# A change to a kernel

A Trainium2 kernel in raw Bass. Each change is traced through the code before it is run; then its result is given, and at the end why.

## The inputs

From the reference program:

~~~python
kernel_name = 'mk_conv_seq_d2_conv_nchw1024_r2_ce673d'
~~~

The reference program's inputs, by name, type and shape:

~~~text
x: float32 [32, 512, 14, 14]
L0_conv_w1: float32 [128, 512, 1, 1]
L0_conv_b1: float32 [128]
L0_conv_g1: float32 [128]
L0_conv_be1: float32 [128]
L0_conv_w2: float32 [128, 128, 3, 3]
L0_conv_b2: float32 [128]
L0_conv_g2: float32 [128]
L0_conv_be2: float32 [128]
L0_conv_w3: float32 [512, 128, 1, 1]
L0_conv_b3: float32 [512]
L0_conv_g3: float32 [512]
L0_conv_be3: float32 [512]
L0_conv_residual_scale: float32 [1]
L1_conv_w1: float32 [128, 512, 1, 1]
L1_conv_w2: float32 [128, 128, 3, 3]
L1_conv_w3: float32 [512, 128, 1, 1]
L1_conv_bias1b: float32 [1]
L1_conv_bias2a: float32 [1]
L1_conv_bias2b: float32 [1]
L1_conv_bias3a: float32 [1]
L1_conv_bias3b: float32 [1]
L1_conv_rscale: float32 [1]
L1_conv_rbias: float32 [1]
~~~

## The kernel

This version passes the check below. Parts that the changes do not touch are left out, as marked.

~~~python
from contextlib import ExitStack
import concourse.bass as bass
from concourse import mybir
F32 = mybir.dt.float32
F32R = mybir.dt.float32r
ALU = mybir.AluOpType
ACT = mybir.ActivationFunctionType
P = 128
IMAGES, CHANNELS, H, W = 32, 512, 14, 14
CT = CHANNELS // P
GI = 2
G = IMAGES // GI
N = GI * H * W
TAPS = 9
W1, W2, W3 = 0, CT, CT + TAPS
WT = CT + TAPS + CT
W12 = CT + TAPS
BANK = 512
BANKS = 8
EPS = 1e-5
TINY = 1e-30
XQ = 4
XS = 4
B1, G1, BE1, B2, G2, BE2, B3, G3, BE3, NPAR = 0, 1, 2, 3, 4, 5, 6, 10, 14, 18
RES_SCALE, RSCALE, RBIAS, BIAS1B, BIAS2A, BIAS2B, BIAS3A, BIAS3B, NSC = 0, 1, 2, 3, 4, 5, 6, 7, 8
def need(engine, sem, value):
    if isinstance(value, int) and value <= 0:
        return
    engine.wait_ge(sem, value)
def build(nc, x_in, w0_in, w1_in, par_in, scal_in, out):
    with ExitStack() as ctx:
# ... lines 32 to 38 left out
        y_at = region(4 * 2 * G * N)
# ... lines 40 to 42 left out
        wl_at = region(4 * WT * P)
        w3_at = region(4 * CT * P)
        t1_at = region(2 * 2 * 4 * N)
        small_at = region(2600)
        def place(name, shape, dtype, offset):
            return nc.alloc_sbuf_tensor_at(name, shape, dtype, offset=offset)
        x = place("x", [P, G, CT, N], F32, x_at)
        y3 = place("y3", [P, 2, G, N], F32, y_at)
        a2 = place("a2", [P, G, N], F32, a_at)
        XB = 4 * CT * N
# ... lines 53 to 56 left out
        stage = place("stage", [P, W12, P], F32, stage_at)
        t2 = [(place(f"t2h_{s}", [P, N], F32R, stage_at + 8 * s * N),
               place(f"t2l_{s}", [P, N], F32R, stage_at + 8 * s * N + 4 * N)) for s in range(2)]
        wh = place("wh", [P, WT, P], F32R, wh_at)
        wl = place("wl", [P, WT, P], F32R, wl_at)
        w3s = place("w3s", [P, CT, P], F32, w3_at)
        t1 = [(place(f"t1h_{s}", [P, N], F32R, t1_at + 2 * s * 4 * N),
               place(f"t1l_{s}", [P, N], F32R, t1_at + (2 * s + 1) * 4 * N)) for s in range(2)]
        def small(name, *shape):
            nonlocal small_at
            n = 1
            for d in shape:
                n *= d
            t = place(name, [P, *shape], F32, small_at)
            small_at += 32 * -(-4 * n // 32)
            return t
        par = small("par", NPAR)
        scal = small("scal", NSC)
        stats = small("stats", 2, G, 6)
        mv = small("mv", 2)
        scale1, shift1 = small("scale1", 1), small("shift1", 1)
        scale2, shift2 = small("scale2", 1), small("shift2", 1)
        scale3, shift3 = small("scale3", CT), small("shift3", CT)
        g3s, be3s = small("g3s", CT), small("be3s", CT)
        one = small("one", 1)
        warm = place("warm", [P, N], mybir.dt.bfloat16, small_at)
        small_at += 32 * -(-2 * N // 32)
        var_eps, std, r0, vrr, gr, mean_off = (small(n, 1) for n in ("var_eps", "std", "r0", "vrr", "gr", "mean_off"))
        half_g = small("half_g", 2 + CT)
        sp = small("sp", 8)
        bias_t1, bias_t2, bias_y = small("bias_t1", 1), small("bias_t2", 1), small("bias_y", 1)
        assert small_at <= at and small_at <= nc.sbuf_usable_end
        ps = ctx.enter_context(nc.psum_tensor("ps", [P, BANKS, BANK], F32))
        def sem(name):
            return ctx.enter_context(nc.semaphore(name))
        x0_loaded = [sem(f"x0_loaded{c}") for c in range(CT)]
        x0h_ready, x0l_ready = sem("x0h_ready"), sem("x0l_ready")
        w03_loaded = sem("w03_loaded")
        mean_ready, a2_scaled, a2b_ready = sem("mean_ready"), sem("a2_scaled"), sem("a2b_ready")
        vector_scaled1 = sem("vector_scaled1")
        one_ready, half_ready, warm_ready = sem("one_ready"), sem("half_ready"), sem("warm_ready")
        xl3_ready, w2h_ready = sem("xl3_ready"), sem("w2h_ready")
        x15h_ready, x15l_ready = sem("x15h_ready"), sem("x15l_ready")
        scaled0, scaled1, x1_first, first_h, first_l = (
            sem(n) for n in ("scaled0", "scaled1", "x1_first", "first_h", "first_l"))
        x1_relu, last_h, last_l, tile2_applied = (sem(n) for n in ("x1_relu", "last_h", "last_l", "tile2_applied"))
        last_sum = sem("last_sum")
        x_loaded = [sem(f"x_loaded{i}") for i in range(XQ)]
        par_loaded, w0_loaded, w0b_loaded, w1_loaded, w1c_loaded = (
            sem(n) for n in ("par_loaded", "w0_loaded", "w0b_loaded", "w1_loaded", "w1c_loaded"))
        out_stored = sem("out_stored")
        dve_done = sem("dve_done")
        pool_done = sem("pool_done")
        sp_ready, sp_exp, sp_log = sem("sp_ready"), sem("sp_exp"), sem("sp_log")
        w1h_ready, w1l_ready, w2_ready, wb1_ready, wb1c_ready = (
            sem(n) for n in ("w1h_ready", "w1l_ready", "w2_ready", "wb1_ready", "wb1c_ready"))
        xh_ready, xl_ready, conv1_done, y1_ready = (sem(n) for n in ("xh_ready", "xl_ready", "conv1_done", "y1_ready"))
        a1_ready, a1l_ready, conv2_done, y2_ready = (sem(n) for n in ("a1_ready", "a1l_ready", "conv2_done", "y2_ready"))
        stats_done = sem("stats_done")
        var_ready, std_ready, bn_ready = sem("var_ready"), sem("std_ready"), sem("bn_ready")
        a2_ready, conv3_done, y3_ready, applied0, added0, added1 = (
            sem(n) for n in ("a2_ready", "conv3_done", "y3_ready", "applied0", "added0", "added1"))
        x1_ready, x1h_ready, x1l_ready, bconv1_done = (sem(n) for n in ("x1_ready", "x1h_ready", "x1l_ready", "bconv1_done"))
        t1h_ready, t1l_ready, bconv2_done = sem("t1h_ready"), sem("t1l_ready"), sem("bconv2_done")
        x1_part, a1h_ready = sem("x1_part"), sem("a1h_ready")
        t2h_ready, t2l_ready, bconv3_done = sem("t2h_ready"), sem("t2l_ready"), sem("bconv3_done")
        sum_ready, y_ready = sem("sum_ready"), sem("y_ready")
        block = ctx.enter_context(nc.Block())
        def rows(ap):
            return ap.rearrange("p (r w) -> p r w", w=GI * W)
        def xg(g):
            return x[:, bass.ds(g, 1), :, :].rearrange("p a c n -> p (a c) n")
        def xt(g, c):
            return x[:, bass.ds(g, 1), c, :].rearrange("p a n -> p (a n)")
        def a2g(g):
            return a2[:, bass.ds(g, 1), :].rearrange("p a n -> p (a n)")
        def y3g(half, g):
            return y3[:, half, bass.ds(g, 1), :].rearrange("p a n -> p (a n)")
        def y3p(half, r):
            return y3[:, half, bass.ds(r * 2, 2), :]
        def xp(r, c):
            return x[:, bass.ds(r * 2, 2), c, :]
        R = G // 2
        SLOTS = BANKS // 2
        VECTOR_PAIRS = tuple(range(3, R, 2))
        SCALAR_PAIRS = tuple(r for r in range(R) if r not in VECTOR_PAIRS)
        @block.sync
        def _(sync):
            def load_x(g, s):
                sync.dma_start(xg(g), x_in[:, bass.ds(g, 1), :, :].rearrange("p a c n -> p (a c) n")).then_inc(x_loaded[s], 16)
            sync.dma_start(stage[:, 0:CT], w0_in[:, 0:CT]).then_inc(w0_loaded, 16)
            for c in range(CT):
                sync.dma_start(x[:, 0, c, :], x_in[:, 0, c, :]).then_inc(x0_loaded[c], 16)
            for g in range(1, XQ):
                load_x(g, g)
            for c in range(CT):
                sync.wait_ge(x0_loaded[c], 16)
            load_x(XQ, 0)
            with sync.Fori(1, G // XQ - 1) as r:
                for s in range(1, XQ + 1):
                    sync.wait_ge(x_loaded[s % XQ], r * 16)
                    load_x(r * XQ + s, s % XQ)
            for s in range(1, XQ):
                sync.wait_ge(x_loaded[s], (G // XQ - 1) * 16)
                load_x(G - XQ + s, s)
            sync.dma_start(stage[:, CT:W12], w0_in[:, CT:W12]).then_inc(w0b_loaded, 16)
            sync.dma_start(w3s[:, :, :], w0_in[:, W3:WT]).then_inc(w03_loaded, 16)
            sync.wait_ge(w1l_ready, 1)
            sync.wait_ge(w2_ready, 1)
            sync.dma_start(stage[:, :, :], w1_in[:, 0:W12]).then_inc(w1_loaded, 16)
            sync.wait_ge(conv3_done, CT * R)
            sync.dma_start(w3s[:, :, :], w1_in[:, W3:WT]).then_inc(w1c_loaded, 16)
            with sync.Fori(0, G - 1) as g:
                sync.wait_ge(y_ready, g + 1)
                sync.dma_start(out[:, bass.ds(g, 1), :, :].rearrange("p a c n -> p (a c) n"), xg(g)).then_inc(out_stored, 16)
            for c in range(CT):
                sync.wait_ge(y_ready, G + c)
                sync.dma_start(out[:, G - 1, c, :], x[:, G - 1, c, :]).then_inc(out_stored, 16)
            sync.wait_ge(out_stored, 16 * (G - 1 + CT))
        @block.gpsimd
        def _(pool):
            def split_low3(g, s):
                pool.wait_ge(xh_ready, g)
                nc.gpsimd.tensor_tensor(xs0[s][1][:, CT - 1, :], xt(g, CT - 1), xs0[s][0][:, CT - 1, :].bitcast(F32), ALU.subtract).then_inc(xl3_ready, 1)
            for s in range(1, XS):
                split_low3(s, s)
            with pool.Fori(1, G // XS - 1) as r:
                for s in range(XS):
                    split_low3(r * XS + s, s)
            for s in range(XS - 1):
                split_low3(G - XS + s, s)
            pool.wait_ge(w2h_ready, 1)
            nc.gpsimd.tensor_tensor(wl[:, W2:W12], stage[:, W2:W12], wh[:, W2:W12].bitcast(F32), ALU.subtract).then_inc(w2_ready, 1)
            pool.wait_ge(w1_loaded, 16)
            pool.wait_ge(conv2_done, G)
            nc.gpsimd.tensor_copy(wh[:, 0:W12], stage[:, :, :]).then_inc(pool_done, 1)
            pool.wait_ge(pool_done, 1)
            nc.gpsimd.tensor_tensor(wl[:, 0:W12], stage[:, :, :], wh[:, 0:W12].bitcast(F32), ALU.subtract).then_inc(wb1_ready, 1)
            with pool.Fori(0, R // 2) as k:
                pool.wait_ge(scaled0, k + 1)
                nc.gpsimd.tensor_tensor(xp(k * 2, 0), xp(k * 2, 0), y3p(0, k * 2), ALU.add).then_inc(added0, 1)
            for r in range(R):
                if r in VECTOR_PAIRS:
                    pool.wait_ge(vector_scaled1, VECTOR_PAIRS.index(r) + 1)
                else:
                    pool.wait_ge(scaled1, SCALAR_PAIRS.index(r) + 1)
                nc.gpsimd.tensor_tensor(xp(r, 1), xp(r, 1), y3p(1, r), ALU.add).then_inc(added1, 1)
            for c in range(3):
                pool.wait_ge(first_h, c + 1)
                nc.gpsimd.tensor_tensor(xs1[0][1][:, c, :], x[:, 0, c, :], xs1[0][0][:, c, :].bitcast(F32), ALU.subtract).then_inc(first_l, 1)
            pool.wait_ge(w1c_loaded, 16)
            nc.gpsimd.tensor_copy(wh[:, W3:WT], w3s[:, :, :]).then_inc(pool_done, 1)
            pool.wait_ge(pool_done, 2)
            nc.gpsimd.tensor_tensor(wl[:, W3:WT], w3s[:, :, :], wh[:, W3:WT].bitcast(F32), ALU.subtract).then_inc(wb1c_ready, 1)
        @block.scalar
        def _(act):
            act.dma_start(par[:, :], par_in).then_inc(par_loaded, 16)
            act.dma_start(scal[:, :], scal_in.rearrange("(a n) -> a n", a=1).to_broadcast([P, NSC])).then_inc(par_loaded, 16)
            act.wait_ge(one_ready, 1)
# ... lines 216 to 218 left out
            def split_high(g, s, r):
                act.wait_ge(x_loaded[s], 16 * (r + (0 if s == 0 else 1)))
                need(act, conv1_done, g - XS + 1)
                nc.scalar.activation(xs0[s][0][:, :, :], xg(g), ACT.Copy).then_inc(xh_ready, 1)
            def evacuate1(g, s):
                act.wait_ge(conv1_done, g + 1)
                nc.scalar.activation(y3g(0, g), ps[:, s, 0:N], ACT.Copy).then_inc(y1_ready, 1)
            for c in range(CT):
                act.wait_ge(x0_loaded[c], 16)
                nc.scalar.activation(xs0[0][0][:, c, :], x[:, 0, c, :], ACT.Copy).then_inc(x0h_ready, 1)
            split_high(1, 1, 0)
            for g in range(XS - 2):
# ... lines 231 to 240 left out
            act.wait_ge(conv1_done, G - XS)
            for c in range(CT):
                nc.scalar.activation(xs0[XS - 1][0][:, c, :], x[:, G - 1, c, :], ACT.Copy).then_inc(x15h_ready, 1)
            for g in range(G - 3, G - 1):
                evacuate1(g, g % XS)
            act.wait_ge(w0b_loaded, 16)
            nc.scalar.activation(wh[:, W2:W12], stage[:, W2:W12], ACT.Copy).then_inc(w2h_ready, 1)
            def square_root(n):
                act.wait_ge(var_ready, n)
                nc.scalar.activation(std[:, :], var_eps[:, :], ACT.Sqrt).then_inc(std_ready, 1)
            square_root(1)
            evacuate1(G - 1, XS - 1)
            act.wait_ge(bn_ready, 1)
            act.wait_ge(y1_ready, G)
            def normalise1(g):
                nc.scalar.activation(y3g(0, g), y3g(0, g), ACT.Relu, bias=shift1[:, 0:1], scale=scale1[:, 0:1]).then_inc(a1_ready, 1)
            def evacuate2(g, s):
                act.wait_ge(conv2_done, g + 1)
                nc.scalar.activation(a2g(g), ps[:, s, 0:N], ACT.Copy).then_inc(y2_ready, 1)
            normalise1(0)
            normalise1(1)
            act.wait_ge(sp_ready, 1)
            nc.scalar.activation(sp[:, 1:2], sp[:, 0:1], ACT.Exp, scale=-1.0).then_inc(sp_exp, 1)
            act.wait_ge(sp_ready, 2)
            nc.scalar.activation(sp[:, 3:4], sp[:, 2:3], ACT.Ln).then_inc(sp_log, 1)
            nc.scalar.activation(std[:, 0:1], one[:, 0:1], ACT.Sqrt)
            evacuate2(0, 0)
            with act.Fori(1, G // 2) as r:
                for s in range(2):
                    normalise1(r * 2 + s)
                    evacuate2(r * 2 + s - 1, (s - 1) % 2)
            square_root(2)
            evacuate2(G - 1, (G - 1) % 2)
            act.wait_ge(bn_ready, 2)
            act.wait_ge(y2_ready, G)
            def normalise2(r):
                a2r = a2[:, bass.ds(r * 2, 2), :]
                nc.scalar.activation(a2r, a2r, ACT.Relu, bias=shift2[:, 0:1], scale=scale2[:, 0:1]).then_inc(a2_ready, 1)
            def evacuate3(tile, r, s):
                act.wait_ge(conv3_done, tile * R + r + 1)
                nc.scalar.activation(y3p(tile % 2, r), ps[:, 2 * s:2 * s + 2, 0:N], ACT.Copy).then_inc(y3_ready, 1)
            def scale_tile(tile, r, done):
                nc.scalar.activation(y3p(tile, r), y3p(tile, r), ACT.Identity,
                                     scale=scale3[:, tile:tile + 1]).then_inc(done, 1)
            normalise2(0)
            normalise2(3)
# ... lines 287 to 307 left out
            def evacuate3_tile3(r):
                act.wait_ge(added1, r + 1)
                evacuate3(3, r, r % SLOTS)
# ... lines 311 to 337 left out
            def second_relu(c):
                nc.scalar.activation(x[:, 1, c, :], x[:, 1, c, :], ACT.Relu, bias=shift3[:, c:c + 1]).then_inc(x1_relu, 1)
            second_relu(0)
            def split_high1(g, s):
                act.wait_ge(x1_ready, g)
                need(act, bconv1_done, g - 1)
                nc.scalar.activation(xs1[s][0][:, :, :], xg(g), ACT.Copy).then_inc(x1h_ready, 1)
            def t1_high(g, s):
                act.wait_ge(bconv1_done, g + 1)
                need(act, bconv2_done, g - 1)
                nc.scalar.activation(t1[s][0][:, :], ps[:, s, 0:N], ACT.Identity, bias=bias_t1[:, 0:1]).then_inc(t1h_ready, 1)
            def t2_high(g, s):
                act.wait_ge(bconv2_done, g + 1)
                need(act, bconv3_done, g - 1)
                nc.scalar.activation(t2[s][0][:, :], ps[:, 2 + s, 0:N], ACT.Identity, bias=bias_t2[:, 0:1]).then_inc(t2h_ready, 1)
            def finish(g):
                act.wait_ge(sum_ready, g + 1)
                nc.scalar.activation(xg(g), xg(g), ACT.Relu, bias=bias_y[:, 0:1]).then_inc(y_ready, 1)
# ... lines 356 to 383 left out
        def _(dve):
            steps = [0]
            def chain(instruction):
                steps[0] += 1
                instruction.then_inc(dve_done, 1)
                dve.wait_ge(dve_done, steps[0])
            nc.vector.memset(warm[:, :], 0.0).then_inc(warm_ready, 1)
            nc.vector.memset(one[:, :], 1.0).then_inc(one_ready, 1)
            dve.wait_ge(w1h_ready, 1)
            nc.vector.tensor_tensor(wl[:, 0:CT], stage[:, 0:CT], wh[:, 0:CT].bitcast(F32), ALU.subtract).then_inc(w1l_ready, 1)
            def split_low(g, s):
                dve.wait_ge(xh_ready, g)
                nc.vector.tensor_tensor(xs0[s][1][:, 0:CT - 1, :], xg(g)[:, 0:CT - 1, :], xs0[s][0][:, 0:CT - 1, :].bitcast(F32),
                                        ALU.subtract).then_inc(xl_ready, 1)
            def gather(half, g, y, ready, count):
                dve.wait_ge(ready, count)
                nc.vector.bn_stats(stats[:, half, bass.ds(g, 1), :].rearrange("p a n -> p (a n)"), y).then_inc(stats_done, 1)
            for c in range(CT):
                dve.wait_ge(x0h_ready, c + 1)
                nc.vector.tensor_tensor(xs0[0][1][:, c, :], x[:, 0, c, :], xs0[0][0][:, c, :].bitcast(F32), ALU.subtract).then_inc(x0l_ready, 1)
            dve.wait_ge(par_loaded, 32)
            for i, c in enumerate((G1, G2)):
                nc.vector.tensor_scalar(half_g[:, i:i + 1], par[:, c:c + 1], -0.5, None, ALU.mult).then_inc(half_ready, 1)
            split_low(1, 1)
            for g in range(XS - 2):
                split_low(g + 2, g + 2)
                gather(0, g, y3g(0, g), y1_ready, g + 1)
            with dve.Fori(1, G // XS - 1) as r:
                for s in range(XS):
                    split_low(r * XS + s, s)
                    gather(0, r * XS + s - 2, y3g(0, r * XS + s - 2), y1_ready, r * XS + s - 1)
            for s in range(XS - 1):
                split_low(G - XS + s, s)
                gather(0, G - XS + s - 2, y3g(0, G - XS + s - 2), y1_ready, G - XS + s - 1)
            for c in range(CT):
                dve.wait_ge(x15h_ready, c + 1)
                nc.vector.tensor_tensor(xs0[XS - 1][1][:, c, :], x[:, G - 1, c, :], xs0[XS - 1][0][:, c, :].bitcast(F32),
                                        ALU.subtract).then_inc(x15l_ready, 1)
            for g in range(G - 3, G - 1):
                gather(0, g, y3g(0, g), y1_ready, g + 1)
            gather(0, G - 1, ps[:, XS - 1, 0:N], conv1_done, G)
            def batch_norm(n, buffer, bias, half_gamma, beta, scale, shift, meanwhile=None):
                meanwhile = meanwhile or (lambda k: None)
                chain(nc.vector.bn_aggr(mv[:, :], stats[:, buffer].rearrange("p g s -> p (g s)")))
                nc.vector.tensor_scalar(var_eps[:, :], mv[:, 1:2], EPS, None, ALU.add).then_inc(var_ready, 1)
                nc.vector.scalar_tensor_tensor(mean_off[:, :], mv[:, 0:1], bias, bias, ALU.add, ALU.subtract).then_inc(mean_ready, 1)
                meanwhile(0)
                meanwhile(1)
                dve.wait_ge(std_ready, n)
                chain(nc.vector.reciprocal(r0[:, :], std[:, :]))
                nc.vector.tensor_tensor(gr[:, :], r0[:, :], half_gamma, ALU.mult)
                last = nc.vector.scalar_tensor_tensor(vrr[:, :], r0[:, :], var_eps[:, :], r0[:, :], ALU.mult, ALU.mult)
                steps[0] += 1
                last.then_inc(dve_done, 1)
                meanwhile(2)
                dve.wait_ge(dve_done, steps[0])
                last = nc.vector.scalar_tensor_tensor(scale, vrr[:, :], -3.0, gr[:, :], ALU.add, ALU.mult)
                steps[0] += 1
                last.then_inc(dve_done, 1)
                meanwhile(3)
                dve.wait_ge(dve_done, steps[0])
                dve.wait_ge(mean_ready, n)
                nc.vector.scalar_tensor_tensor(shift, mean_off[:, :], scale, beta, ALU.mult, ALU.subtract, reverse1=True).then_inc(bn_ready, 1)
                dve.wait_ge(bn_ready, n)
            def col(c, w=1):
                return par[:, c:c + w]
            dve.wait_ge(half_ready, 2)
            dve.wait_ge(stats_done, G)
            batch_norm(1, 0, col(B1), half_g[:, 0:1], col(BE1), scale1[:, :], shift1[:, :])
            def split1(g, s):
                need(dve, conv2_done, g - 1)
                dve.wait_ge(a1_ready, g + 1)
                nc.vector.tensor_scalar(t1[s][0][:, :], y3g(0, g), 1.0, None, ALU.mult).then_inc(a1h_ready, 1)
                dve.wait_ge(a1h_ready, g + 1)
                nc.vector.tensor_tensor(t1[s][1][:, :], y3g(0, g), t1[s][0][:, :].bitcast(F32), ALU.subtract).then_inc(a1l_ready, 1)
            split1(0, 0)
            split1(1, 1)
            s_ = scal[:, RES_SCALE:RES_SCALE + 1]
            nc.vector.scalar_tensor_tensor(sp[:, 0:1], s_, -1.0, s_, ALU.mult, ALU.max).then_inc(sp_ready, 1)
            dve.wait_ge(sp_exp, 1)
            nc.vector.tensor_scalar(sp[:, 2:3], sp[:, 1:2], 1.0, None, ALU.add).then_inc(sp_ready, 1)
            dve.wait_ge(sp_ready, 2)
            chain(nc.vector.tensor_scalar(sp[:, 4:5], sp[:, 2:3], -1.0, TINY, ALU.add, ALU.add))
            chain(nc.vector.reciprocal(sp[:, 5:6], sp[:, 4:5]))
            dve.wait_ge(sp_log, 1)
            chain(nc.vector.scalar_tensor_tensor(sp[:, 6:7], sp[:, 3:4], TINY, sp[:, 5:6], ALU.add, ALU.mult))
            chain(nc.vector.tensor_tensor(sp[:, 4:5], sp[:, 6:7], sp[:, 1:2], ALU.mult))
            chain(nc.vector.scalar_tensor_tensor(sp[:, 7:8], s_, 0.0, sp[:, 4:5], ALU.max, ALU.add))
            nc.vector.tensor_scalar(g3s[:, :], par[:, G3:G3 + CT], sp[:, 7:8], None, ALU.mult)
            chain(nc.vector.tensor_scalar(be3s[:, :], par[:, BE3:BE3 + CT], sp[:, 7:8], None, ALU.mult))
            chain(nc.vector.tensor_scalar(half_g[:, 2:2 + CT], g3s[:, :], -0.5, None, ALU.mult))
            def sc(c):
                return scal[:, c:c + 1]
            nc.vector.tensor_tensor(bias_t1[:, :], sc(BIAS1B), sc(BIAS2A), ALU.add)
            nc.vector.tensor_tensor(bias_t2[:, :], sc(BIAS2B), sc(BIAS3A), ALU.add)
            chain(nc.vector.scalar_tensor_tensor(bias_y[:, :], sc(BIAS3B), sc(RSCALE), sc(RBIAS), ALU.mult, ALU.add))
            gather(0, 0, a2g(0), y2_ready, 1)
            with dve.Fori(1, G // 2) as r:
                for s in range(2):
                    split1(r * 2 + s, s)
                    gather(0, r * 2 + s - 1, a2g(r * 2 + s - 1), y2_ready, r * 2 + s)
            gather(0, G - 1, ps[:, (G - 1) % 2, 0:N], conv2_done, G)
            dve.wait_ge(stats_done, 2 * G)
            batch_norm(2, 0, col(B2), half_g[:, 1:2], col(BE2), scale2[:, :], shift2[:, :])
            def gather3(tile, r, i):
                if i == 0:
                    dve.wait_ge(y3_ready, tile * R + r + 1)
                g = r * 2 + i
                nc.vector.bn_stats(stats[:, tile % 2, bass.ds(g, 1), :].rearrange("p a n -> p (a n)"), y3g(tile % 2, g)).then_inc(stats_done, 1)
            def norm3(tile, meanwhile=None):
                dve.wait_ge(stats_done, (3 + tile) * G)
                batch_norm(3 + tile, tile % 2, col(B3 + tile), half_g[:, 2 + tile:3 + tile], be3s[:, tile:tile + 1],
                           scale3[:, tile:tile + 1], shift3[:, tile:tile + 1], meanwhile)
            def apply(g, c):
                return nc.vector.scalar_tensor_tensor(xt(g, c), y3g(c % 2, g), scale3[:, c:c + 1], xt(g, c), ALU.mult, ALU.add)
            def apply_tile0(r):
                nc.vector.scalar_tensor_tensor(xp(r, 0), y3p(0, r), scale3[:, 0:1], xp(r, 0), ALU.mult, ALU.add).then_inc(applied0, 1)
            for r in (1, 2):
                nc.vector.tensor_scalar(a2[:, 2 * r:2 * r + 2, :], a2[:, 2 * r:2 * r + 2, :], scale2[:, 0:1], shift2[:, 0:1],
                                        ALU.mult, ALU.add).then_inc(a2_scaled, 1)
                dve.wait_ge(a2_scaled, r)
                nc.vector.tensor_scalar(a2[:, 2 * r:2 * r + 2, :], a2[:, 2 * r:2 * r + 2, :], 0.0, None, ALU.max).then_inc(a2b_ready, 1)
            with dve.Fori(0, R // 4) as k:
                for j in range(4):
# ... lines 508 to 530 left out
            def shift_relu(g, c):
                return nc.vector.tensor_scalar(xt(g, c), xt(g, c), shift3[:, c:c + 1], 0.0, ALU.add, ALU.max)
            def block0_sum(g):
                apply(g, 2)
                apply(g, 3).then_inc(x1_part, 1)
                shift_relu(g, 0)
# ... lines 537 to 541 left out
            def split_low1(g, s):
                dve.wait_ge(x1h_ready, g)
                nc.vector.tensor_tensor(xs1[s][1][:, :, :], xg(g), xs1[s][0][:, :, :].bitcast(F32), ALU.subtract).then_inc(x1l_ready, 1)
            def t1_low(g, s):
                dve.wait_ge(t1h_ready, g + 1)
                nc.vector.scalar_tensor_tensor(t1[s][1][:, :], ps[:, s, 0:N], bias_t1[:, 0:1], t1[s][0][:, :].bitcast(F32),
                                               ALU.add, ALU.subtract).then_inc(t1l_ready, 1)
            def t2_low(g, s):
                dve.wait_ge(t2h_ready, g + 1)
                nc.vector.scalar_tensor_tensor(t2[s][1][:, :], ps[:, 2 + s, 0:N], bias_t2[:, 0:1], t2[s][0][:, :].bitcast(F32),
                                               ALU.add, ALU.subtract).then_inc(t2l_ready, 1)
            def add_result(g):
                dve.wait_ge(bconv3_done, g + 1)
                nc.vector.scalar_tensor_tensor(xg(g), ps[:, 4:8, 0:N], scal[:, RSCALE:RSCALE + 1], xg(g),
                                               ALU.mult, ALU.add).then_inc(sum_ready, 1)
# ... lines 557 to 600 left out
        def _(pe):
# ... lines 602 to 606 left out
            def in_image(shift, size):
                return slice(max(-shift, 0), size - max(shift, 0)), slice(max(shift, 0), size - max(-shift, 0))
            def conv_1x1(bank, split):
                return products(bank, [(W1 + c, split[0][:, c, :], split[1][:, c, :]) for c in range(CT)])
            def tap(bank, k, w, v, start, stop):
                (rows_out, rows_in), (cols_out, cols_in) = in_image(k // 3 - 1, H), in_image(GI * (k % 3 - 1), GI * W)
                return nc.tensor.matmul(rows(ps[:, bank, 0:N])[:, rows_out, cols_out], w[:, W2 + k, :], rows(v[:, :])[:, rows_in, cols_in],
                                        start=start, stop=stop)
            TAP_ORDER = sorted(range(TAPS), key=lambda k: k != TAPS // 2)
            def conv_3x3(bank, split):
                h, l = split
                for i, k in enumerate(TAP_ORDER):
                    for j, (w, v) in enumerate(((wh, h), (wh, l), (wl, h))):
                        last = tap(bank, k, w, v, i + j == 0, i == TAPS - 1 and j == 2)
                return last
            def conv_3x3_first(bank, split, high_ready, low_ready):
                pe.wait_ge(high_ready, 1)
                for i, k in enumerate(TAP_ORDER):
                    for w in (wh, wl):
                        tap(bank, k, w, split[0], i == 0 and w is wh, False)
                pe.wait_ge(low_ready, 1)
                for k in TAP_ORDER:
                    last = tap(bank, k, wh, split[1], False, k == TAP_ORDER[-1])
                return last
# ... lines 631 to 635 left out
            def products_1x1_by_tile(bank, split, ready, fill=(0,) * CT, last_high=None):
                for c in range(CT):
                    keep_warm(fill[c], 1)
                    if c == CT - 1 and last_high:
                        pe.wait_ge(*last_high)
                    else:
                        pe.wait_ge(*ready[c])
                    h, l = split[0][:, c, :], split[1][:, c, :]
                    for i, (w, v) in enumerate(((wh, h), (wl, h), (wh, l))):
                        if c == CT - 1 and last_high and i == 2:
                            pe.wait_ge(*ready[c])
                        last = nc.tensor.matmul(ps[:, bank, 0:N], w[:, W1 + c, :], v, start=c + i == 0, stop=c == CT - 1 and i == 2)
                return last
            def keep_warm(count, bank=BANKS - 1):
                for i in range(count):
                    nc.tensor.matmul(ps[:, bank, 0:N], warm[:, 0:P], warm[:, :], start=True, stop=True)
            pe.wait_ge(warm_ready, 1)
            keep_warm(10)
            pe.wait_ge(w1l_ready, 1)
            products_1x1_by_tile(0, xs0[0], [(x0l_ready, c + 1) for c in range(CT)]).then_inc(conv1_done, 1)
            for s in range(1, XS):
# ... lines 657 to 659 left out
                    conv1(r * XS + s, s)
            for s in range(XS - 1):
                conv1(G - XS + s, s)
            pe.wait_ge(y1_ready, G - XS)
            products_1x1_by_tile(XS - 1, xs0[XS - 1], [(x15l_ready, c + 1) for c in range(CT)]).then_inc(conv1_done, 1)
            keep_warm(28)
            def conv2(g, s):
                pe.wait_ge(a1l_ready, g + 1)
                need(pe, y2_ready, g - 1)
                conv_3x3(s, t1[s]).then_inc(conv2_done, 1)
            pe.wait_ge(w2_ready, 1)
            conv_3x3_first(0, t1[0], a1h_ready, a1l_ready).then_inc(conv2_done, 1)
            conv2(1, 1)
            with pe.Fori(1, G // 2) as r:
                for s in range(2):
                    conv2(r * 2 + s, s)
            keep_warm(22)
            def conv3(tile, r, s):
                if tile == 0 and r in (1, 2):
                    pe.wait_ge(a2b_ready, r)
                elif tile == 0:
                    pe.wait_ge(a2_ready, 1 if r == 0 else r - 1)
                need(pe, y3_ready, tile * R + r - SLOTS + 1)
                for i in range(2):
                    last = nc.tensor.matmul(ps[:, 2 * s + i, 0:N], w3s[:, tile, :], a2g(r * 2 + i), start=True, stop=True)
                last.then_inc(conv3_done, 1)
            pe.wait_ge(w03_loaded, 16)
            for s in range(SLOTS):
# ... lines 688 to 698 left out
            def b_conv2(g, s):
                pe.wait_ge(t1l_ready, g + 1)
                need(pe, t2l_ready, g - 1)
                conv_3x3(2 + s, t1[s]).then_inc(bconv2_done, 1)
            def b_conv3(g, s):
                pe.wait_ge(t2l_ready, g + 1)
# ... lines 705 to 726 left out
def kernel(x, L0_conv_w1, L0_conv_b1, L0_conv_g1, L0_conv_be1, L0_conv_w2, L0_conv_b2, L0_conv_g2, L0_conv_be2,
# ... lines 728 to 738 left out
    def columns(*vectors):
        return np.ascontiguousarray(np.concatenate([np.asarray(v).reshape(-1, P).T for v in vectors], axis=1))
# ... lines 741 to 751 left out
    args = [nc.dram_tensor(n, a.shape, mybir.dt.from_np(a.dtype), kind="ExternalInput").ap() for n, a in arrays.items()]
    out = nc.dram_tensor("out_dram", (P, G, CT, N), F32, kind="ExternalOutput").ap()
# ... lines 754 to 758 left out
~~~

## The check

Each version is built for the chip and then run in the instruction-level simulator with its race detector on. The run must end, and the outputs must be finite and agree with the reference within bounds. A version can fail by a data race, a semaphore race, a deadlock, NaN or inf, wrong values, a read of memory that it has not written, or a refusal by the build. The simulator fills memory that was never written with NaN and refuses most reads of bytes that still belong to an earlier tile. The race detector takes semaphore waits and drains, with what follows from them, as order. Queue order serves between TensorE's matmuls and transposes, except in the row-tile case below; on another engine it does not order a compute instruction's write after an earlier compute instruction's read, whatever the distance. It also counts as data races, when nothing orders them, two engines on one PSUM bank and 32-partition quadrant, reads included; two matmuls from different row tiles of one tiling mode into one bank and quadrant; and two Pool instructions in which different Q7 cores both read or both write the same 16 partitions, the cores being counted from each operand's start partition. A wait on an engine's compute instruction covers its earlier compute instructions. Most reads of SBUF or PSUM bytes last written under another tensor's name are refused, padding included.

## Change 1, to the kernel above

~~~diff
--- before.py
+++ after.py
@@ -60,6 +60,12 @@
         wh = place("wh", [P, WT, P], F32R, wh_at)
         wl = place("wl", [P, WT, P], F32R, wl_at)
         w3s = place("w3s", [P, CT, P], F32, w3_at)
+        usum = place("usum", [P, 2, 3, P], F32, wl_at + 4 * (W2 + 6) * P)
+        a1p = place("a1p", [P, 2, H + 2, GI * W], F32, t1_at)
+        VB = 4 * 4 * N
+        vf = [place(f"vf_{b}", [P, 4, N], F32, y_at + 4 * G * N + b * VB) for b in range(2)]
+        vl = [place(f"vl_{b}", [P, 4, N], F32R, y_at + 4 * G * N + b * VB) for b in range(2)]
+        vh = [place(f"vh_{b}", [P, 4, N], F32R, y_at + 4 * G * N + (2 + b) * VB) for b in range(2)]
         t1 = [(place(f"t1h_{s}", [P, N], F32R, t1_at + 2 * s * 4 * N),
                place(f"t1l_{s}", [P, N], F32R, t1_at + (2 * s + 1) * 4 * N)) for s in range(2)]
         def small(name, *shape):
@@ -95,7 +101,7 @@
         mean_ready, a2_scaled, a2b_ready = sem("mean_ready"), sem("a2_scaled"), sem("a2b_ready")
         vector_scaled1 = sem("vector_scaled1")
         one_ready, half_ready, warm_ready = sem("one_ready"), sem("half_ready"), sem("warm_ready")
-        xl3_ready, w2h_ready = sem("xl3_ready"), sem("w2h_ready")
+        xl3_ready = sem("xl3_ready")
         x15h_ready, x15l_ready = sem("x15h_ready"), sem("x15l_ready")
         scaled0, scaled1, x1_first, first_h, first_l = (
             sem(n) for n in ("scaled0", "scaled1", "x1_first", "first_h", "first_l"))
@@ -108,17 +114,20 @@
         dve_done = sem("dve_done")
         pool_done = sem("pool_done")
         sp_ready, sp_exp, sp_log = sem("sp_ready"), sem("sp_exp"), sem("sp_log")
-        w1h_ready, w1l_ready, w2_ready, wb1_ready, wb1c_ready = (
-            sem(n) for n in ("w1h_ready", "w1l_ready", "w2_ready", "wb1_ready", "wb1c_ready"))
+        w1h_ready, w1l_ready, wb1_ready, wb1c_ready = (
+            sem(n) for n in ("w1h_ready", "w1l_ready", "wb1_ready", "wb1c_ready"))
         xh_ready, xl_ready, conv1_done, y1_ready = (sem(n) for n in ("xh_ready", "xl_ready", "conv1_done", "y1_ready"))
-        a1_ready, a1l_ready, conv2_done, y2_ready = (sem(n) for n in ("a1_ready", "a1l_ready", "conv2_done", "y2_ready"))
+        a1_ready, conv2_done = (sem(n) for n in ("a1_ready", "conv2_done"))
         stats_done = sem("stats_done")
         var_ready, std_ready, bn_ready = sem("var_ready"), sem("std_ready"), sem("bn_ready")
         a2_ready, conv3_done, y3_ready, applied0, added0, added1 = (
             sem(n) for n in ("a2_ready", "conv3_done", "y3_ready", "applied0", "added0", "added1"))
         x1_ready, x1h_ready, x1l_ready, bconv1_done = (sem(n) for n in ("x1_ready", "x1h_ready", "x1l_ready", "bconv1_done"))
         t1h_ready, t1l_ready, bconv2_done = sem("t1h_ready"), sem("t1l_ready"), sem("bconv2_done")
-        x1_part, a1h_ready = sem("x1_part"), sem("a1h_ready")
+        x1_part = sem("x1_part")
+        v03_ready, v12_ready, vh_ready, vl_ready = (sem(n) for n in ("v03_ready", "v12_ready", "vh_ready", "vl_ready"))
+        y2a_ready, y2b_ready, y2_ready, pad_ready, usum_ready, uh_ready, ul_pool, ul_ready = (
+            sem(n) for n in ("y2a_ready", "y2b_ready", "y2_ready", "pad_ready", "usum_ready", "uh_ready", "ul_pool", "ul_ready"))
         t2h_ready, t2l_ready, bconv3_done = sem("t2h_ready"), sem("t2l_ready"), sem("bconv3_done")
         sum_ready, y_ready = sem("sum_ready"), sem("y_ready")
         block = ctx.enter_context(nc.Block())
@@ -138,6 +147,16 @@
             return x[:, bass.ds(r * 2, 2), c, :]
         R = G // 2
         SLOTS = BANKS // 2
+        HALF = H // 2
+        RW = GI * W
+        def a1_shifted(shift):
+            return a1p[:, :, shift:shift + H, :].rearrange("p g (j k) w -> p k g j w", k=2)
+        def products4(ap):
+            return ap.rearrange("p k (g j w) -> p k g j w", g=2, j=HALF)
+        def a2_rows(p):
+            return a2[:, 2 * p:2 * p + 2, :].rearrange("p g (j k w) -> p k (g j) w", k=2, w=RW)
+        def by_row(ap):
+            return ap.rearrange("p (j w) -> p j w", w=RW)
         VECTOR_PAIRS = tuple(range(3, R, 2))
         SCALAR_PAIRS = tuple(r for r in range(R) if r not in VECTOR_PAIRS)
         @block.sync
@@ -152,6 +171,7 @@
             for c in range(CT):
                 sync.wait_ge(x0_loaded[c], 16)
             load_x(XQ, 0)
+            sync.dma_start(stage[:, CT:W12], w0_in[:, CT:W12]).then_inc(w0b_loaded, 16)
             with sync.Fori(1, G // XQ - 1) as r:
                 for s in range(1, XQ + 1):
                     sync.wait_ge(x_loaded[s % XQ], r * 16)
@@ -159,10 +179,12 @@
             for s in range(1, XQ):
                 sync.wait_ge(x_loaded[s], (G // XQ - 1) * 16)
                 load_x(G - XQ + s, s)
-            sync.dma_start(stage[:, CT:W12], w0_in[:, CT:W12]).then_inc(w0b_loaded, 16)
             sync.dma_start(w3s[:, :, :], w0_in[:, W3:WT]).then_inc(w03_loaded, 16)
             sync.wait_ge(w1l_ready, 1)
-            sync.wait_ge(w2_ready, 1)
+            sync.wait_ge(uh_ready, 2)
+            sync.wait_ge(usum_ready, 3)
+            sync.wait_ge(ul_pool, 1)
+            sync.wait_ge(ul_ready, 1)
             sync.dma_start(stage[:, :, :], w1_in[:, 0:W12]).then_inc(w1_loaded, 16)
             sync.wait_ge(conv3_done, CT * R)
             sync.dma_start(w3s[:, :, :], w1_in[:, W3:WT]).then_inc(w1c_loaded, 16)
@@ -185,10 +207,17 @@
                     split_low3(r * XS + s, s)
             for s in range(XS - 1):
                 split_low3(G - XS + s, s)
-            pool.wait_ge(w2h_ready, 1)
-            nc.gpsimd.tensor_tensor(wl[:, W2:W12], stage[:, W2:W12], wh[:, W2:W12].bitcast(F32), ALU.subtract).then_inc(w2_ready, 1)
+            pool.wait_ge(uh_ready, 1)
+            nc.gpsimd.tensor_tensor(wl[:, W2:W2 + 3], stage[:, W2:W2 + 3], wh[:, W2:W2 + 3].bitcast(F32), ALU.subtract).then_inc(ul_pool, 1)
+            for p in range(R):
+                b = p % 2
+                pool.wait_ge(a1_ready, p + 1)
+                need(pool, conv2_done, 4 * (p - 1))
+                even, odd = a1_shifted(1)[:, 0], a1_shifted(1)[:, 1]
+                nc.gpsimd.tensor_tensor(products4(vf[b][:, :, :])[:, 2], even, odd, ALU.add).then_inc(v12_ready, 1)
+                nc.gpsimd.tensor_tensor(products4(vf[b][:, :, :])[:, 3], odd, even, ALU.subtract).then_inc(v12_ready, 1)
             pool.wait_ge(w1_loaded, 16)
-            pool.wait_ge(conv2_done, G)
+            pool.wait_ge(conv2_done, 4 * R)
             nc.gpsimd.tensor_copy(wh[:, 0:W12], stage[:, :, :]).then_inc(pool_done, 1)
             pool.wait_ge(pool_done, 1)
             nc.gpsimd.tensor_tensor(wl[:, 0:W12], stage[:, :, :], wh[:, 0:W12].bitcast(F32), ALU.subtract).then_inc(wb1_ready, 1)
@@ -244,7 +273,8 @@
             for g in range(G - 3, G - 1):
                 evacuate1(g, g % XS)
             act.wait_ge(w0b_loaded, 16)
-            nc.scalar.activation(wh[:, W2:W12], stage[:, W2:W12], ACT.Copy).then_inc(w2h_ready, 1)
+            nc.scalar.activation(wh[:, W2:W2 + 3], stage[:, W2:W2 + 3], ACT.Copy).then_inc(uh_ready, 1)
+            nc.scalar.activation(wh[:, W2 + 3:W2 + 6], stage[:, W2 + 6:W12], ACT.Copy, scale=-1.0).then_inc(uh_ready, 1)
             def square_root(n):
                 act.wait_ge(var_ready, n)
                 nc.scalar.activation(std[:, :], var_eps[:, :], ACT.Sqrt).then_inc(std_ready, 1)
@@ -252,27 +282,45 @@
             evacuate1(G - 1, XS - 1)
             act.wait_ge(bn_ready, 1)
             act.wait_ge(y1_ready, G)
-            def normalise1(g):
-                nc.scalar.activation(y3g(0, g), y3g(0, g), ACT.Relu, bias=shift1[:, 0:1], scale=scale1[:, 0:1]).then_inc(a1_ready, 1)
-            def evacuate2(g, s):
-                act.wait_ge(conv2_done, g + 1)
-                nc.scalar.activation(a2g(g), ps[:, s, 0:N], ACT.Copy).then_inc(y2_ready, 1)
+            def normalise1(p):
+                need(act, v03_ready, p)
+                need(act, v12_ready, 2 * p)
+                nc.scalar.activation(a1p[:, :, 1:H + 1, :].rearrange("p g h w -> p g (h w)"), y3p(0, p), ACT.Relu,
+                                     bias=shift1[:, 0:1], scale=scale1[:, 0:1]).then_inc(a1_ready, 1)
+            def v_high(p, k):
+                if k == 0:
+                    act.wait_ge(v03_ready, p + 1)
+                else:
+                    act.wait_ge(v12_ready, 2 * p + 2)
+                nc.scalar.activation(vh[p % 2][:, 2 * k:2 * k + 2, :], vf[p % 2][:, 2 * k:2 * k + 2, :], ACT.Copy).then_inc(vh_ready, 1)
+            def evacuate2(p):
+                act.wait_ge(conv2_done, 4 * p + 2)
+                bank = 4 * (p % 2)
+                nc.scalar.activation(a2_rows(p), ps[:, bank:bank + 2, 0:N].rearrange("p k (j w) -> p k j w", w=RW), ACT.Copy).then_inc(y2a_ready, 1)
+            act.wait_ge(pad_ready, 1)
             normalise1(0)
-            normalise1(1)
-            act.wait_ge(sp_ready, 1)
-            nc.scalar.activation(sp[:, 1:2], sp[:, 0:1], ACT.Exp, scale=-1.0).then_inc(sp_exp, 1)
-            act.wait_ge(sp_ready, 2)
-            nc.scalar.activation(sp[:, 3:4], sp[:, 2:3], ACT.Ln).then_inc(sp_log, 1)
-            nc.scalar.activation(std[:, 0:1], one[:, 0:1], ACT.Sqrt)
-            evacuate2(0, 0)
-            with act.Fori(1, G // 2) as r:
-                for s in range(2):
-                    normalise1(r * 2 + s)
-                    evacuate2(r * 2 + s - 1, (s - 1) % 2)
+            act.wait_ge(usum_ready, 3)
+            nc.scalar.activation(wh[:, W2 + 6:W2 + 12], usum[:, :, :, :].rearrange("p k c n -> p (k c) n"), ACT.Copy, scale=0.5).then_inc(uh_ready, 1)
+            v_high(0, 0)
+            v_high(0, 1)
+            for p in range(R):
+                if p + 1 < R:
+                    normalise1(p + 1)
+                    v_high(p + 1, 0)
+                evacuate2(p)
+                if p + 1 < R:
+                    v_high(p + 1, 1)
+                if p == 0:
+                    act.wait_ge(sp_ready, 1)
+                    nc.scalar.activation(sp[:, 1:2], sp[:, 0:1], ACT.Exp, scale=-1.0).then_inc(sp_exp, 1)
+                if p == 1:
+                    act.wait_ge(sp_ready, 2)
+                    nc.scalar.activation(sp[:, 3:4], sp[:, 2:3], ACT.Ln).then_inc(sp_log, 1)
+                if p == 2:
+                    nc.scalar.activation(std[:, 0:1], one[:, 0:1], ACT.Sqrt)
             square_root(2)
-            evacuate2(G - 1, (G - 1) % 2)
             act.wait_ge(bn_ready, 2)
-            act.wait_ge(y2_ready, G)
+            act.wait_ge(y2_ready, R)
             def normalise2(r):
                 a2r = a2[:, bass.ds(r * 2, 2), :]
                 nc.scalar.activation(a2r, a2r, ACT.Relu, bias=shift2[:, 0:1], scale=scale2[:, 0:1]).then_inc(a2_ready, 1)
@@ -412,7 +460,17 @@
                 for s in range(XS):
                     split_low(r * XS + s, s)
                     gather(0, r * XS + s - 2, y3g(0, r * XS + s - 2), y1_ready, r * XS + s - 1)
+            def transform_weights():
+                dve.wait_ge(w0b_loaded, 16)
+                g0, g1, g2 = (stage[:, W2 + 3 * i:W2 + 3 * i + 3, :] for i in range(3))
+                nc.vector.tensor_tensor(usum[:, 0], g0, g2, ALU.add).then_inc(usum_ready, 1)
+                dve.wait_ge(usum_ready, 1)
+                nc.vector.tensor_tensor(usum[:, 1], usum[:, 0], g1, ALU.subtract).then_inc(usum_ready, 1)
+                dve.wait_ge(usum_ready, 2)
+                nc.vector.tensor_tensor(usum[:, 0], usum[:, 0], g1, ALU.add).then_inc(usum_ready, 1)
             for s in range(XS - 1):
+                if s == 1:
+                    transform_weights()
                 split_low(G - XS + s, s)
                 gather(0, G - XS + s - 2, y3g(0, G - XS + s - 2), y1_ready, G - XS + s - 1)
             for c in range(CT):
@@ -447,42 +505,84 @@
                 dve.wait_ge(bn_ready, n)
             def col(c, w=1):
                 return par[:, c:c + w]
+            nc.vector.memset(a1p[:, :, 0:H + 2:H + 1, :], 0.0).then_inc(pad_ready, 1)
             dve.wait_ge(half_ready, 2)
             dve.wait_ge(stats_done, G)
             batch_norm(1, 0, col(B1), half_g[:, 0:1], col(BE1), scale1[:, :], shift1[:, :])
-            def split1(g, s):
-                need(dve, conv2_done, g - 1)
-                dve.wait_ge(a1_ready, g + 1)
-                nc.vector.tensor_scalar(t1[s][0][:, :], y3g(0, g), 1.0, None, ALU.mult).then_inc(a1h_ready, 1)
-                dve.wait_ge(a1h_ready, g + 1)
-                nc.vector.tensor_tensor(t1[s][1][:, :], y3g(0, g), t1[s][0][:, :].bitcast(F32), ALU.subtract).then_inc(a1l_ready, 1)
-            split1(0, 0)
-            split1(1, 1)
+            def v_outer(p):
+                dve.wait_ge(a1_ready, p + 1)
+                need(dve, conv2_done, 4 * (p - 1))
+                for k in range(2):
+                    last = nc.vector.tensor_tensor(products4(vf[p % 2][:, :, :])[:, k], a1_shifted(0)[:, k], a1_shifted(2)[:, k], ALU.subtract)
+                last.then_inc(v03_ready, 1)
+            def v_low(p, k):
+                dve.wait_ge(vh_ready, 2 * p + k + 1)
+                part = slice(2 * k, 2 * k + 2)
+                nc.vector.tensor_tensor(vl[p % 2][:, part, :], vf[p % 2][:, part, :], vh[p % 2][:, part, :].bitcast(F32),
+                                        ALU.subtract).then_inc(vl_ready, 1)
+            def y2_sum(p):
+                dve.wait_ge(conv2_done, 4 * p + 3)
+                dve.wait_ge(y2a_ready, p + 1)
+                m = by_row(ps[:, 4 * (p % 2) + 2, 0:N])
+                nc.vector.tensor_tensor(a2_rows(p), a2_rows(p), m.unsqueeze(1).broadcast_to([P, 2, 2 * HALF, RW]), ALU.add).then_inc(y2b_ready, 1)
+            def y2_last(p):
+                dve.wait_ge(conv2_done, 4 * p + 4)
+                dve.wait_ge(y2b_ready, p + 1)
+                m = by_row(ps[:, 4 * (p % 2) + 3, 0:N])
+                nc.vector.tensor_tensor(a2_rows(p)[:, 0], a2_rows(p)[:, 0], m, ALU.add)
+                nc.vector.tensor_tensor(a2_rows(p)[:, 1], a2_rows(p)[:, 1], m, ALU.subtract).then_inc(y2_ready, 1)
+            def y2_stats(p):
+                dve.wait_ge(y2_ready, p + 1)
+                for g in (2 * p, 2 * p + 1):
+                    nc.vector.bn_stats(stats[:, 0, g, :], a2[:, g, :]).then_inc(stats_done, 1)
+            dve.wait_ge(uh_ready, 2)
+            nc.vector.scalar_tensor_tensor(wl[:, W2 + 3:W2 + 6], stage[:, W2 + 6:W12], -1.0, wh[:, W2 + 3:W2 + 6].bitcast(F32),
+                                           ALU.mult, ALU.subtract).then_inc(ul_ready, 1)
+            v_outer(0)
+            dve.wait_ge(uh_ready, 3)
+            nc.vector.scalar_tensor_tensor(wl[:, W2 + 6:W2 + 12], usum[:, :, :, :].rearrange("p k c n -> p (k c) n"), 0.5,
+                                           wh[:, W2 + 6:W2 + 12].bitcast(F32), ALU.mult, ALU.subtract).then_inc(ul_ready, 1)
+            v_low(0, 0)
             s_ = scal[:, RES_SCALE:RES_SCALE + 1]
-            nc.vector.scalar_tensor_tensor(sp[:, 0:1], s_, -1.0, s_, ALU.mult, ALU.max).then_inc(sp_ready, 1)
-            dve.wait_ge(sp_exp, 1)
-            nc.vector.tensor_scalar(sp[:, 2:3], sp[:, 1:2], 1.0, None, ALU.add).then_inc(sp_ready, 1)
-            dve.wait_ge(sp_ready, 2)
-            chain(nc.vector.tensor_scalar(sp[:, 4:5], sp[:, 2:3], -1.0, TINY, ALU.add, ALU.add))
-            chain(nc.vector.reciprocal(sp[:, 5:6], sp[:, 4:5]))
-            dve.wait_ge(sp_log, 1)
-            chain(nc.vector.scalar_tensor_tensor(sp[:, 6:7], sp[:, 3:4], TINY, sp[:, 5:6], ALU.add, ALU.mult))
-            chain(nc.vector.tensor_tensor(sp[:, 4:5], sp[:, 6:7], sp[:, 1:2], ALU.mult))
-            chain(nc.vector.scalar_tensor_tensor(sp[:, 7:8], s_, 0.0, sp[:, 4:5], ALU.max, ALU.add))
-            nc.vector.tensor_scalar(g3s[:, :], par[:, G3:G3 + CT], sp[:, 7:8], None, ALU.mult)
-            chain(nc.vector.tensor_scalar(be3s[:, :], par[:, BE3:BE3 + CT], sp[:, 7:8], None, ALU.mult))
-            chain(nc.vector.tensor_scalar(half_g[:, 2:2 + CT], g3s[:, :], -0.5, None, ALU.mult))
+            def softplus_first():
+                nc.vector.scalar_tensor_tensor(sp[:, 0:1], s_, -1.0, s_, ALU.mult, ALU.max).then_inc(sp_ready, 1)
+            def softplus_exp():
+                dve.wait_ge(sp_exp, 1)
+                nc.vector.tensor_scalar(sp[:, 2:3], sp[:, 1:2], 1.0, None, ALU.add).then_inc(sp_ready, 1)
+                dve.wait_ge(sp_ready, 2)
+                chain(nc.vector.tensor_scalar(sp[:, 4:5], sp[:, 2:3], -1.0, TINY, ALU.add, ALU.add))
+                chain(nc.vector.reciprocal(sp[:, 5:6], sp[:, 4:5]))
             def sc(c):
                 return scal[:, c:c + 1]
-            nc.vector.tensor_tensor(bias_t1[:, :], sc(BIAS1B), sc(BIAS2A), ALU.add)
-            nc.vector.tensor_tensor(bias_t2[:, :], sc(BIAS2B), sc(BIAS3A), ALU.add)
-            chain(nc.vector.scalar_tensor_tensor(bias_y[:, :], sc(BIAS3B), sc(RSCALE), sc(RBIAS), ALU.mult, ALU.add))
-            gather(0, 0, a2g(0), y2_ready, 1)
-            with dve.Fori(1, G // 2) as r:
-                for s in range(2):
-                    split1(r * 2 + s, s)
-                    gather(0, r * 2 + s - 1, a2g(r * 2 + s - 1), y2_ready, r * 2 + s)
-            gather(0, G - 1, ps[:, (G - 1) % 2, 0:N], conv2_done, G)
+            def softplus_log():
+                dve.wait_ge(sp_log, 1)
+                chain(nc.vector.scalar_tensor_tensor(sp[:, 6:7], sp[:, 3:4], TINY, sp[:, 5:6], ALU.add, ALU.mult))
+                chain(nc.vector.tensor_tensor(sp[:, 4:5], sp[:, 6:7], sp[:, 1:2], ALU.mult))
+                chain(nc.vector.scalar_tensor_tensor(sp[:, 7:8], s_, 0.0, sp[:, 4:5], ALU.max, ALU.add))
+                nc.vector.tensor_scalar(g3s[:, :], par[:, G3:G3 + CT], sp[:, 7:8], None, ALU.mult)
+                chain(nc.vector.tensor_scalar(be3s[:, :], par[:, BE3:BE3 + CT], sp[:, 7:8], None, ALU.mult))
+                chain(nc.vector.tensor_scalar(half_g[:, 2:2 + CT], g3s[:, :], -0.5, None, ALU.mult))
+                nc.vector.tensor_tensor(bias_t1[:, :], sc(BIAS1B), sc(BIAS2A), ALU.add)
+                nc.vector.tensor_tensor(bias_t2[:, :], sc(BIAS2B), sc(BIAS3A), ALU.add)
+                chain(nc.vector.scalar_tensor_tensor(bias_y[:, :], sc(BIAS3B), sc(RSCALE), sc(RBIAS), ALU.mult, ALU.add))
+            softplus_first()
+            for p in range(R):
+                if p > 0:
+                    y2_last(p - 1)
+                v_low(p, 1)
+                if p + 1 < R:
+                    v_outer(p + 1)
+                if p > 0:
+                    y2_stats(p - 1)
+                if p + 1 < R:
+                    v_low(p + 1, 0)
+                y2_sum(p)
+                if p == 1:
+                    softplus_exp()
+                if p == 2:
+                    softplus_log()
+            y2_last(R - 1)
+            y2_stats(R - 1)
             dve.wait_ge(stats_done, 2 * G)
             batch_norm(2, 0, col(B2), half_g[:, 1:2], col(BE2), scale2[:, :], shift2[:, :])
             def gather3(tile, r, i):
@@ -663,16 +763,40 @@
             pe.wait_ge(y1_ready, G - XS)
             products_1x1_by_tile(XS - 1, xs0[XS - 1], [(x15l_ready, c + 1) for c in range(CT)]).then_inc(conv1_done, 1)
             keep_warm(28)
-            def conv2(g, s):
-                pe.wait_ge(a1l_ready, g + 1)
-                need(pe, y2_ready, g - 1)
-                conv_3x3(s, t1[s]).then_inc(conv2_done, 1)
-            pe.wait_ge(w2_ready, 1)
-            conv_3x3_first(0, t1[0], a1h_ready, a1l_ready).then_inc(conv2_done, 1)
-            conv2(1, 1)
-            with pe.Fori(1, G // 2) as r:
-                for s in range(2):
-                    conv2(r * 2 + s, s)
+            WINDOW = (1, 0, 2)
+            def product(bank, k, dw, w, v, start, stop):
+                cols_out, cols_in = in_image(GI * (dw - 1), RW)
+                return nc.tensor.matmul(by_row(ps[:, bank, 0:N])[:, :, cols_out], w[:, W2 + 3 * k + dw, :], by_row(v[:, k, :])[:, :, cols_in],
+                                        start=start, stop=stop)
+            def conv2(p, k):
+                h, l = vh[p % 2], vl[p % 2]
+                for i, dw in enumerate(WINDOW):
+                    for j, (w, v) in enumerate(((wh, h), (wh, l), (wl, h))):
+                        last = product(4 * (p % 2) + k, k, dw, w, v, i + j == 0, i + j == 4)
+                last.then_inc(conv2_done, 1)
+            pe.wait_ge(ul_pool, 1)
+            pe.wait_ge(ul_ready, 1)
+            pe.wait_ge(vh_ready, 1)
+            for k in range(2):
+                for dw in WINDOW:
+                    for w in (wh, wl):
+                        product(k, k, dw, w, vh[0], dw == 1 and w is wh, False)
+            pe.wait_ge(vl_ready, 1)
+            for k in range(2):
+                for dw in WINDOW:
+                    last = product(k, k, dw, wh, vl[0], False, dw == WINDOW[-1])
+                last.then_inc(conv2_done, 1)
+            for p in range(R):
+                if p > 0:
+                    pe.wait_ge(vl_ready, 2 * p + 1)
+                    need(pe, y2_ready, p - 1)
+                    conv2(p, 0)
+                    conv2(p, 1)
+                else:
+                    pe.wait_ge(ul_ready, 2)
+                pe.wait_ge(vl_ready, 2 * p + 2)
+                conv2(p, 2)
+                conv2(p, 3)
             keep_warm(22)
             def conv3(tile, r, s):
                 if tile == 0 and r in (1, 2):
~~~

### Trace

1. The diff, hunk by hunk.
   - Placements: `usum` over `wl` slots 10..15; `a1p` over `t1`; `vf`/`vl` on the same bytes and `vh`, all in `y3` half 1.
   - Semaphores: `w2h_ready`, `w2_ready`, `a1l_ready`, `a1h_ready` go; the `v03`, `v12`, `vh`, `vl`, `y2a`, `y2b`, `pad`, `usum`, `uh`, `ul` names come.
   - Views: `a1_shifted`, `products4`, `a2_rows`, `by_row`.
   - Sync: the `stage[:, CT:W12]` load moves earlier; new waits stand before the `w1_in` load.
   - Pool: low part of three weight rows, then `v` products 2 and 3 per pair; `conv2_done` target 4R.
   - ACT: weight copies, `normalise1` into `a1p`, `v_high`, `evacuate2` of two banks.
   - DVE: `transform_weights`, pad memset, `v_outer`, `v_low`, `y2_sum`, `y2_last`, `y2_stats`; softplus split up.
   - PE: `product`/`conv2(p, k)` into bank `4 * (p % 2) + k`; `keep_warm(22)` stays as context.

2. Constants: N=392, G=16, R=8, RW=28, HALF=7. `vf` is 4*4*392 = 6272 bytes; four such blocks make 25088 = 4*G*N, exactly `y3` half 1. `a1p` takes 2*16*28*4 = 3584 bytes against 6272 at `t1_at`. `usum` is six slots of `wl`, 10..15, below WT=17. No bytes are added. `region` and the `xs0` placement are partly left out, so the exact aliasing of `xs0` is not seen.

3. Is the algebra right? `v_outer` gives d0-d2 for k=0 and d1-d3 for k=1; Pool gives d1+d2 and d2-d1. The weights are g0, -g2 (`scale=-1.0`), (g0+g1+g2)/2 and (g0-g1+g2)/2. The even row needs m0+m2+m3, the odd one m1+m2-m3. `y2_sum` adds bank k=2 to both; `y2_last` adds k=3 to `[:, 0]` and subtracts it from `[:, 1]`. It matches.

4. Shapes. `a2_rows(p)`: g stride 392 and j stride 56 merge, since 7*56=392, giving [P,2,14,28]. The PSUM view is also [P,2,14,28]. DVE takes one PSUM tensor per instruction, which the Trainium skill's PSUM page allows. Pool operands are all SBUF. The column window for dw=0 is 2:28 out and 0:26 in; dw=1 comes first with full width and `start`, so every column is started. `stop` falls at i+j=4, the last product.

5. Weights. The usum chain waits for `usum_ready` 1 and 2 between dependent instructions. ACT reads `usum` after `usum_ready` 3. DVE overwrites it in place as `wl` after `uh_ready` 3, so the ACT read has ended. PE waits for `ul_pool` 1, `ul_ready` 1, later `ul_ready` 2, each behind the matching `uh_ready`. The removed `w2_ready` wait on sync guarded the stage readers; these are now ACT (`uh_ready` 2), DVE (`usum_ready` 3, `ul_ready` 1) and Pool (`ul_pool` 1), all named before `stage` is reloaded. The early load touches only slots 4..12, while conv1 splits read 0..3.

6. `a1p` reuse. `normalise1(1)` needs `v03_ready` 1 and `v12_ready` 2; `normalise1(7)` needs 7 and 14. Both readers of the previous pair are covered. The pads are written once, and `pad_ready` reaches DVE's read through ACT and `a1_ready`.

7. `vf`/`vh`/`vl` reuse. Pair p=2 uses buffer 0 again: DVE and Pool need `conv2_done` 4, all of pair 0. For p=7 they need 24, all pairs through 5. ACT's `vh` write waits on `v03_ready` or `v12_ready`, which stand behind that same wait. `vl` over `vf` is written after `vh_ready` 2p+k+1, so ACT has read `vf`, and PE reads under the name `vl`. Closed.

8. Does the new order deadlock? First trip: ACT emits a1 1, uh 3; DVE v03 1; ACT vh 1, Pool v12 2, ACT vh 2. ACT p=0: `normalise1(1)`, then `v_high(1, 0)` waits for v03 2; DVE gets there after `v_low(0, 1)` with vh 2. `evacuate2(0)` needs `conv2_done` 2, which PE gives after vl 1. Middle, p=1: ACT waits for `sp_ready` 2 after `evacuate2(1)` and `v_high(2, 1)`; DVE's `softplus_exp` follows `y2_sum(1)`, which needs only y2a 2. `sp_exp` was given at ACT p=0. At p=2 `sp_log` is already issued. Last trip has no p+1 parts. No cycle appears.

9. Counts: stats gain 2 per pair, 16 in all, so `stats_done` 2G is met; `y2_ready` ends at 8=R; `conv2_done` ends at 32=4R.

10. PSUM within the loop. Pair p uses banks 0..3 or 4..7. PE at p=2 needs `y2_ready` 1, and `y2_last(0)` stands behind `y2b_ready` 1 and `y2a_ready` 1, so all four banks of pair 0 are evacuated. The same holds for p=7 with `y2_ready` 6. Inside a pair ACT reads banks b, b+1 while PE writes b+2, b+3: different banks. Before pair 0, the bank 3 readers are ahead of `vh_ready` 1.

11. PSUM after the loop. The context line is `keep_warm(22)`, with `def keep_warm(count, bank=BANKS - 1)` writing `ps[:, bank, 0:N]` with `start=True`. That is bank 7. Formerly conv2 used only banks 0 and 1, so bank 7 was idle. Now pair 7 has p%2=1, and `conv2(7, 3)` writes bank 4+3 = 7. Who reads it? `y2_last(R - 1)`: `dve.wait_ge(conv2_done, 4 * p + 4)`, then `ps[:, 4 * (p % 2) + 3, 0:N]`, bank 7, twice. Does anything hold the warm matmuls until that read? Between `conv2(p, 3)` at p=7 and `keep_warm(22)` there is no wait, and `keep_warm` has none inside. PE's last waits are `vl_ready` 16 and `y2_ready` 6, both before the read of pair 7. Nothing on DVE's side orders its read before them either.

12. What follows: once `conv2_done` reaches 32, the first warm matmul is already queued on bank 7, all four quadrants, while DVE must still wait for `y2b_ready` 8 and read. The PSUM page calls a TensorE write beside a VectorE read of one bank and quadrant a collision. Since `warm` is zero, the last product would also be replaced by zeros. `keep_warm(28)` before the loop is harmless: bank 7 is first used by pair 1, in PE order.

13. Remaining: `normalise2` waits for `bn_ready` 2 and `y2_ready` R; `evacuate3` writes `y3` half 0 behind `conv3_done`, which follows all `normalise1` reads. No further fault is found there.

14. Weighing: the single fault is the unordered PE write against the DVE read on bank 7, present on every schedule because no semaphore joins them. The wrong values it would cause come after the race is reported. The forecast is a data race on PSUM bank 7 between `keep_warm(22)` and `y2_last(7)`.

Verdict before the run: it fails with a data race (chance of passing: 3 in 100).

### Result

The version failed with a data race.

~~~text
PsumBankConflict: PSUM bank conflict (core 0): DVE READ(ps) and the earlier PE WRITE(ps) both use PSUM bank 7, partitions 0-31, and nothing orders them: the earlier instruction is PE instruction #538 and engine DVE is only synchronized with PE instructions through #518.
Prior Instruction I-2360 :  PE Matmult out=[dt.float32@ps_set+3584:[[4096, 128], [1, 392]]] in=[dt.bfloat16@warm_97_set:[[392, 128], [1, 392]], dt.bfloat16@warm_97_set:[[392, 128], [1, 128]]] start_tensor_calc=True stop_tensor_calc=True tile_size=(128, 128) tile_position=(0, 0) 
Current Instruction I-1188 : DVE TensorTensor wait:S[y2b_ready]>=8 out=[dt.float32@a2_51_set+5488:[[6272, 128], [56, 14], [1, 28]]] in=[dt.float32@a2_51_set+5488:[[6272, 128], [56, 14], [1, 28]], dt.float32@ps_set+3584:[[4096, 128], [1, 392]]] op=AluOpType.add 
~~~

## Trying a fix

Step 11 found this fault. Element offset 3584 is 7 * 512, bank 7; the PE write from `warm_97_set` is `keep_warm(22)`. The DVE add waiting for `y2b_ready` 8 is `y2_last(7)`, at a2 offset 5488 = 14 * 392. The warm-up needs a bank whose readers have finished.

~~~diff
--- before.py
+++ after.py
@@ -798,5 +798,5 @@
                 conv2(p, 2)
                 conv2(p, 3)
-            keep_warm(22)
+            keep_warm(22, 0)
             def conv3(tile, r, s):
                 if tile == 0 and r in (1, 2):
~~~

Bank 0 last holds pair 6. `y2_last(6)` stands before `v_low(7, 1)` on DVE and behind ACT's `evacuate2(6)` through `y2a_ready` and `y2b_ready`. But pair 7 itself uses banks 4 to 7, so its readers are untouched. PE's wait for `vl_ready` 16 therefore covers every bank 0 read. Later `conv3` writes follow in PE order with `start=True`. No count or space changes; the remaining risk is a second fault in later or left-out code. Chance of passing: 88 in 100.

The patched version passed the check.

The pass confirms that the pair 7 reads on bank 7 are no longer met by the warm matmuls, and that no later fault was hidden; the patched version was not run on a chip. The patch cures the fault: it moves the writes to a bank already read out and adds no wait. It gives up no part of the change. The left-out `keep_warm` uses could not be read.

## Why change 1 failed

The rule is the collision rule of the Trainium skill's PSUM page: a TensorE write and a VectorE read of one bank and quadrant need an order between them. Before the change, conv2 used only banks 0 and 1, so the default `bank=BANKS - 1` of `keep_warm` met no reader there. A chip would be harmed if the two overlapped, by a collision error and bad reads, and also if a warm matmul wrote first, since `y2_last(7)` would then read zeros in place of the last product.

The trace in hindsight. The forecast was right, and step 11 decided it.

Step 8 has one false phrase: `y2_sum(1)` "needs only y2a 2". It also waits for `conv2_done` 4 * 1 + 3 = 7. That count needs `vl_ready` 4 from `v_low(1, 1)`, which stands earlier on DVE and needs `vh_ready` 4 from ACT's p=0 trip, so the no-deadlock finding holds.

The patched version keeps the weight transform, buffer reuse and softplus order, so its pass settles those doubts for the check, the `xs0` placement that step 2 left open included.

To carry over. When a change spreads results over more PSUM banks, look at every unchanged access to those banks, such as a warm-up matmul with a default bank, and find what orders it against each use by another engine.
